# Rescheduling of the DLRM tower kernel: product banks swapped, tail chunks rebalanced, transposes and weight splits moved between phases

A Trainium2 kernel in raw Bass, reviewed for correctness before it was run.

## The reference

~~~python
import numpy as np
import jax
import jax.numpy as jnp
def _softmax(x, axis=-1):
    return jax.nn.softmax(x, axis=axis)
def _gelu(x):
    return jax.nn.gelu(x, approximate=True)
def _silu(x):
    return jax.nn.silu(x)
def _sigmoid(x):
    return jax.nn.sigmoid(x)
def _layernorm(x, axis=-1, eps=1e-05):
    m = jnp.mean(x, axis=axis, keepdims=True)
    v = jnp.var(x, axis=axis, keepdims=True)
    return (x - m) / jnp.sqrt(v + eps)
def _scatter_add(tgt, idx, src, axis=0):
    return tgt.at[idx].add(src)
def _segment_sum(src, seg, n):
    return jax.ops.segment_sum(src, seg, n)
kernel_name = 'mk_dlrm_tower_d1_rec_r8_b48892'
def setup_inputs(seed: int=0):
    np.random.seed(seed)
    _w = jnp.asarray
    def _rec_inputs():
        import jax
        import jax.numpy as jnp
        _tk = jax.random.key(seed)
        ids = jnp.stack([jax.random.randint(jax.random.fold_in(_tk, 200 + f), (2048,), 0, v, jnp.int32) for f, v in enumerate([1000, 1000, 12500, 1250, 12500, 1250, 125000, 1000, 1000, 1250, 1000, 1250, 1000, 1000, 1000, 1250, 1000, 1000, 12500, 12500, 1000, 12500, 1000, 12500, 1250, 12500])], axis=1)
        tbl_0 = 0.05 * jax.random.normal(jax.random.fold_in(_tk, 500 + 0), (1000, 128), jnp.float32)
        tbl_1 = 0.05 * jax.random.normal(jax.random.fold_in(_tk, 500 + 1), (1000, 128), jnp.float32)
        tbl_2 = 0.05 * jax.random.normal(jax.random.fold_in(_tk, 500 + 2), (12500, 128), jnp.float32)
        tbl_3 = 0.05 * jax.random.normal(jax.random.fold_in(_tk, 500 + 3), (1250, 128), jnp.float32)
        tbl_4 = 0.05 * jax.random.normal(jax.random.fold_in(_tk, 500 + 4), (12500, 128), jnp.float32)
        tbl_5 = 0.05 * jax.random.normal(jax.random.fold_in(_tk, 500 + 5), (1250, 128), jnp.float32)
        tbl_6 = 0.05 * jax.random.normal(jax.random.fold_in(_tk, 500 + 6), (125000, 128), jnp.float32)
        tbl_7 = 0.05 * jax.random.normal(jax.random.fold_in(_tk, 500 + 7), (1000, 128), jnp.float32)
        tbl_8 = 0.05 * jax.random.normal(jax.random.fold_in(_tk, 500 + 8), (1000, 128), jnp.float32)
        tbl_9 = 0.05 * jax.random.normal(jax.random.fold_in(_tk, 500 + 9), (1250, 128), jnp.float32)
        tbl_10 = 0.05 * jax.random.normal(jax.random.fold_in(_tk, 500 + 10), (1000, 128), jnp.float32)
        tbl_11 = 0.05 * jax.random.normal(jax.random.fold_in(_tk, 500 + 11), (1250, 128), jnp.float32)
        tbl_12 = 0.05 * jax.random.normal(jax.random.fold_in(_tk, 500 + 12), (1000, 128), jnp.float32)
        tbl_13 = 0.05 * jax.random.normal(jax.random.fold_in(_tk, 500 + 13), (1000, 128), jnp.float32)
        tbl_14 = 0.05 * jax.random.normal(jax.random.fold_in(_tk, 500 + 14), (1000, 128), jnp.float32)
        tbl_15 = 0.05 * jax.random.normal(jax.random.fold_in(_tk, 500 + 15), (1250, 128), jnp.float32)
        tbl_16 = 0.05 * jax.random.normal(jax.random.fold_in(_tk, 500 + 16), (1000, 128), jnp.float32)
        tbl_17 = 0.05 * jax.random.normal(jax.random.fold_in(_tk, 500 + 17), (1000, 128), jnp.float32)
        tbl_18 = 0.05 * jax.random.normal(jax.random.fold_in(_tk, 500 + 18), (12500, 128), jnp.float32)
        tbl_19 = 0.05 * jax.random.normal(jax.random.fold_in(_tk, 500 + 19), (12500, 128), jnp.float32)
        tbl_20 = 0.05 * jax.random.normal(jax.random.fold_in(_tk, 500 + 20), (1000, 128), jnp.float32)
        tbl_21 = 0.05 * jax.random.normal(jax.random.fold_in(_tk, 500 + 21), (12500, 128), jnp.float32)
        tbl_22 = 0.05 * jax.random.normal(jax.random.fold_in(_tk, 500 + 22), (1000, 128), jnp.float32)
        tbl_23 = 0.05 * jax.random.normal(jax.random.fold_in(_tk, 500 + 23), (12500, 128), jnp.float32)
        tbl_24 = 0.05 * jax.random.normal(jax.random.fold_in(_tk, 500 + 24), (1250, 128), jnp.float32)
        tbl_25 = 0.05 * jax.random.normal(jax.random.fold_in(_tk, 500 + 25), (12500, 128), jnp.float32)
        _rk = jax.random.fold_in(_tk, 7)
        r_dense_features = -0.000292821 + 1.00034 * jax.random.normal(jax.random.fold_in(_rk, 101), (2048, 128), jnp.float32)
        W_top1 = 0.0405887 * jax.random.normal(jax.random.fold_in(_tk, 801), (607, 512), jnp.float32)
        W_top2 = 0.0441942 * jax.random.normal(jax.random.fold_in(_tk, 802), (512, 256), jnp.float32)
        W_top3 = 0.0625 * jax.random.normal(jax.random.fold_in(_tk, 803), (256, 1), jnp.float32)
        b_top1 = jnp.zeros((512,), jnp.float32)
        b_top2 = jnp.zeros((256,), jnp.float32)
        return (r_dense_features, ids, tbl_0, tbl_1, tbl_2, tbl_3, tbl_4, tbl_5, tbl_6, tbl_7, tbl_8, tbl_9, tbl_10, tbl_11, tbl_12, tbl_13, tbl_14, tbl_15, tbl_16, tbl_17, tbl_18, tbl_19, tbl_20, tbl_21, tbl_22, tbl_23, tbl_24, tbl_25, W_top1, b_top1, W_top2, b_top2, W_top3)
    r_dense_features, ids, tbl_0, tbl_1, tbl_2, tbl_3, tbl_4, tbl_5, tbl_6, tbl_7, tbl_8, tbl_9, tbl_10, tbl_11, tbl_12, tbl_13, tbl_14, tbl_15, tbl_16, tbl_17, tbl_18, tbl_19, tbl_20, tbl_21, tbl_22, tbl_23, tbl_24, tbl_25, W_top1, b_top1, W_top2, b_top2, W_top3 = _rec_inputs()
    def _L0_rec_setup():
        import jax, jax.numpy as jnp
        import numpy as np
        F = 26
        _TRIU_I, _TRIU_J = np.triu_indices(F + 1, k=1)
        key = jax.random.key(seed)
        k1, k2 = jax.random.split(key)
        B, D = (4096, 128)
        dense_features = jax.random.normal(k1, (B, D), dtype=jnp.float32)
        sparse_features = jax.random.normal(k2, (B, F, D), dtype=jnp.float32)
        return {'dense_features': dense_features, 'sparse_features': sparse_features}
    _L0_rec_all = _L0_rec_setup()
    _L0_rec_in = {k: v for k, v in _L0_rec_all.items() if k in ()}
    del _L0_rec_all
    return {'r_dense_features': r_dense_features, 'ids': ids, 'tbl_0': tbl_0, 'tbl_1': tbl_1, 'tbl_2': tbl_2, 'tbl_3': tbl_3, 'tbl_4': tbl_4, 'tbl_5': tbl_5, 'tbl_6': tbl_6, 'tbl_7': tbl_7, 'tbl_8': tbl_8, 'tbl_9': tbl_9, 'tbl_10': tbl_10, 'tbl_11': tbl_11, 'tbl_12': tbl_12, 'tbl_13': tbl_13, 'tbl_14': tbl_14, 'tbl_15': tbl_15, 'tbl_16': tbl_16, 'tbl_17': tbl_17, 'tbl_18': tbl_18, 'tbl_19': tbl_19, 'tbl_20': tbl_20, 'tbl_21': tbl_21, 'tbl_22': tbl_22, 'tbl_23': tbl_23, 'tbl_24': tbl_24, 'tbl_25': tbl_25, 'W_top1': W_top1, 'b_top1': b_top1, 'W_top2': W_top2, 'b_top2': b_top2, 'W_top3': W_top3}
def reference(r_dense_features, ids, tbl_0, tbl_1, tbl_2, tbl_3, tbl_4, tbl_5, tbl_6, tbl_7, tbl_8, tbl_9, tbl_10, tbl_11, tbl_12, tbl_13, tbl_14, tbl_15, tbl_16, tbl_17, tbl_18, tbl_19, tbl_20, tbl_21, tbl_22, tbl_23, tbl_24, tbl_25, W_top1, b_top1, W_top2, b_top2, W_top3):
    import jax
    import jax.numpy as jnp
    def _L0_rec_ref(dense_features, sparse_features):
        import jax, jax.numpy as jnp
        import numpy as np
        F = 26
        _TRIU_I, _TRIU_J = np.triu_indices(F + 1, k=1)
        combined = jnp.concatenate([dense_features[:, None, :], sparse_features], axis=1)
        interactions = jnp.einsum('bfd,bgd->bfg', combined, combined)
        interactions_flat = interactions[:, _TRIU_I, _TRIU_J]
        return jnp.concatenate([dense_features, interactions_flat], axis=1)
    e = jnp.stack([tbl_0[ids[:, 0]], tbl_1[ids[:, 1]], tbl_2[ids[:, 2]], tbl_3[ids[:, 3]], tbl_4[ids[:, 4]], tbl_5[ids[:, 5]], tbl_6[ids[:, 6]], tbl_7[ids[:, 7]], tbl_8[ids[:, 8]], tbl_9[ids[:, 9]], tbl_10[ids[:, 10]], tbl_11[ids[:, 11]], tbl_12[ids[:, 12]], tbl_13[ids[:, 13]], tbl_14[ids[:, 14]], tbl_15[ids[:, 15]], tbl_16[ids[:, 16]], tbl_17[ids[:, 17]], tbl_18[ids[:, 18]], tbl_19[ids[:, 19]], tbl_20[ids[:, 20]], tbl_21[ids[:, 21]], tbl_22[ids[:, 22]], tbl_23[ids[:, 23]], tbl_24[ids[:, 24]], tbl_25[ids[:, 25]]], axis=1)
    z = _L0_rec_ref(r_dense_features, e)
    z = z.reshape(z.shape[0], -1)
    h = jnp.concatenate([z, r_dense_features], axis=1)
    h = jnp.maximum(h @ W_top1 + b_top1, 0.0)
    h = jnp.maximum(h @ W_top2 + b_top2, 0.0)
    y = h @ W_top3
    return y
_drawn_inputs = setup_inputs
def setup_inputs(seed=0):
    import zlib
    import numpy as np
    out = dict(_drawn_inputs(seed))
    spreads = {'b_top1': (0.0, 0.1), 'b_top2': (0.0, 0.1)}
    factors = {}
    for name, (base, spread) in spreads.items():
        noise = np.random.default_rng([zlib.crc32(name.encode()), seed]).standard_normal(out[name].shape)
        drawn = base * np.exp(spread * noise) if base else spread * noise
        out[name] = jnp.asarray(drawn.astype(out[name].dtype))
    for name, factor in factors.items():
        out[name] = (out[name] * factor).astype(out[name].dtype)
    return out
~~~

## The kernel before

This version passed the check below.

~~~python
from contextlib import ExitStack
import concourse.bass as bass
from concourse import mybir
F32 = mybir.dt.float32
F16 = mybir.dt.float16
F32R = mybir.dt.float32r
I32 = mybir.dt.int32
ALU = mybir.AluOpType
ACT = mybir.ActivationFunctionType
P = 128
BATCH, D = 2048, 128
VOCAB = [1000, 1000, 12500, 1250, 12500, 1250, 125000, 1000, 1000, 1250, 1000, 1250, 1000,
         1000, 1000, 1250, 1000, 1000, 12500, 12500, 1000, 12500, 1000, 12500, 1250, 12500]
H1, H2 = 512, 256
SLOTS = len(VOCAB) + 1
COLS = SLOTS - 1
PAIRS = SLOTS * COLS // 2
PAIR_START = [c * COLS - c * (c - 1) // 2 for c in range(COLS)]
PICKED = [12, 13, 14, 16, 17, 22]
NX = len(PICKED)
ROWS = 1000
VP, VQ = 125, ROWS // 125
assert all(VOCAB[f] == ROWS for f in PICKED)
HI, LO = 0, 1
BATCHES = [(0, 1, 4), (4, 1, 4), (8, 1, 4), (12, 4, 2), (19, 1, 4), (24, 1, 3)]
NB = len(BATCHES)
HB = NB // 2
assert NB % 2 == 0
ARRIVING = [s + k * step for s, step, count in BATCHES for k in range(count)]
PLACE = [sum(x[2] for x in BATCHES[:b]) for b in range(NB)]
NG = len(ARRIVING) - 1
assert sorted(ARRIVING + [f + 1 for f in PICKED]) == list(range(SLOTS))
TILES = BATCH // P
TP = 2
PHASES = TILES // TP
NS = TP * P
RING = 4
ROUNDS = TILES // RING
assert RING == 2 * TP
GT = P // 4
GROUPS = TP * GT
PITCH = 32
KZ = PAIRS // 3
M1, M2 = H1 // P, H2 // P
PIECES = NX + 4
U_Z, U_ZT, U_H1, U_H2 = 0, 4, 6, 8
USES = 9
V, S = 0, 1
EMPTIER = [S, V, S, V, V, V, S, S, S]
CHUNKS = [range(0, 4), range(0), range(4, 6), range(6, 7), range(7, 8), range(8, 9)]
assert len(CHUNKS) == NX
FIRST_TILE = [range(0), range(0), range(0, 1), range(1, 3), range(3, 5), range(5, 6)]
SECOND_TILE = [range(0, 1), range(1, 3), range(3, 4), range(4, 5), range(5, 6)]
SECOND_AT_START = [range(0)] * 4 + [range(NB)]
assert len(FIRST_TILE) == NX
def even(batches):
    return [b for b in batches if b % 2 == 0]
def odd(batches):
    return [b for b in batches if b % 2 == 1]
def emptied(engine, uses):
    return sum(e == engine for e in EMPTIER[:uses])
def dlrm_tower(nc, dense, ids, tables, w1_in, b1_in, w2_in, b2_in, w3_in, out):
    with ExitStack() as ctx:
        def sb(name, shape, dt):
            return ctx.enter_context(nc.sbuf_tensor(name, shape, dt))
        def psum(name, shape):
            return ctx.enter_context(nc.psum_tensor(name, shape, F32))
        def sem(name):
            return ctx.enter_context(nc.semaphore(name))
        ident = sb("ident", [P, P], F32)
        ident16 = sb("ident16", [P, P], F16)
        vocab_i = sb("vocab_i", [P, VQ], I32)
        vocab_f = sb("vocab_f", [P, VQ], F32)
        ids_all = sb("ids_all", [P, TILES, len(VOCAB)], I32)
        ids16 = sb("ids16", [P, NX, TILES], F16)
        ids_phase = sb("ids_phase", [P, NX, TP], F16)
        ids_tile = sb("ids_tile", [P, RING, len(VOCAB)], I32)
        arrived = sb("arrived", [P, RING, NG + 1, D], F32)
        cols = sb("cols", [P, TP, P, PITCH], F32)
        pairs = sb("pairs", [GROUPS, 4, PAIRS], F32)
        ids_wide = sb("ids_wide", [P, 2, NS], F16)
        onehot = sb("onehot", [P, 2, VQ, NS], F32R)
        table = sb("table", [P, NX, 2, VQ * D], F32R)
        h1_full = sb("h1_full", [P, M1, NS], F32)
        h2 = sb("h2", [P, M2, NS], F32)
        w1 = sb("w1", [P, 2, 4, M1, P], F32R)
        w2 = sb("w2", [P, 2, M1, M2, P], F32R)
        with nc.sbuf_tensor("prod", [P, COLS, GROUPS], F32) as prod:
            pass
        h1 = sb("h1", [P, 2, M1, NS], F32R)
        with nc.sbuf_tensor("raw", [P, 2, VQ * D], F32) as raw:
            pass
        pairs_t = sb("pairs_t", [P, 2, 3, NS], F32R)
        dense_t = sb("dense_t", [P, 2, NS], F32R)
        w3 = sb("w3", [P, M2], F32)
        b1 = sb("b1", [P, M1], F32)
        b2 = sb("b2", [P, M2], F32)
        y_all = sb("y_all", [P, TILES], F32)
        ps_ids = psum("ps_ids", [P, NS])
        ps_pick_y = psum("ps_pick_y", [P, 2, NS])
        ps_pick, ps_y = ps_pick_y[:, 0, :], ps_pick_y[:, 1, 0:TP]
        ps_tr = psum("ps_tr", [P, 2, 4 * P])
        ps_prod = psum("ps_prod", [P, 4, 4, P])
        s_raw = [sem("s_raw0"), sem("s_raw1")]
        s_sum = sem("s_sum")
        s_hi = sem("s_hi")
        s_lo = sem("s_lo")
        s_ids = sem("s_ids")
        s_ids16 = sem("s_ids16")
        s_ident = sem("s_ident")
        s_ident0 = sem("s_ident0")
        s_const = sem("s_const")
        s_small = sem("s_small")
        s_zero = sem("s_zero")
        s_phase = sem("s_phase")
        s_idt = [sem(f"s_idt{k}") for k in range(RING)]
        s_dense = [sem(f"s_dense{k}") for k in range(RING)]
        s_rows = [sem(f"s_rows{k}") for k in range(RING)]
        s_wide_ps = sem("s_wide_ps")
        s_wide = sem("s_wide")
        s_onehot = sem("s_onehot")
        s_pick = sem("s_pick")
        s_picked = sem("s_picked")
        s_tr = sem("s_tr")
        s_cols = [sem("s_cols_v"), sem("s_cols_s")]
        s_prod_ps = sem("s_prod_ps")
        s_prod = [sem("s_prod_v"), sem("s_prod_s")]
        s_dense_hi = sem("s_dense_hi")
        s_dense_lo = sem("s_dense_lo")
        s_pairs_hi = sem("s_pairs_hi")
        s_h1_hi = sem("s_h1_hi")
        s_h1_lo = sem("s_h1_lo")
        s_tail_ps = sem("s_tail_ps")
        s_tail = [sem("s_tail_v"), sem("s_tail_s")]
        s_y_ps = sem("s_y_ps")
        s_y = sem("s_y")
        s_turn = sem("s_turn")
        s_turn_pe = sem("s_turn_pe")
        s_out = sem("s_out")
        ids_rows = ids.rearrange("(p t) f -> p t f", t=TILES)
        dense_rows = dense.rearrange("(p t) d -> p t d", t=TILES)
        def batch_columns(t, b):
            s0, step, count = BATCHES[b]
            return cols[:, t, :, s0:s0 + (count - 1) * step + 1:step].rearrange("d p s -> d s p")
        def empty_batch(engine, copy, me, n, t, b):
            count = BATCHES[b][2]
            engine.wait_ge(s_tr, (n * TP + t) * NB + b + 1)
            copy(batch_columns(t, b), ps_tr[:, b % 2, 0:count * P].rearrange("d (s p) -> d s p", s=count)
                 ).then_inc(s_cols[me], 1)
        def empty_products(copy, t, h, done):
            b = 2 * (h % 2)
            g = t * GT + 8 * h
            for j in range(4):
                at = slice(32 * j, 32 * j + 32)
                for_j = ps_prod[at, b:b + 2, :, j * COLS:(j + 1) * COLS].rearrange("r b g c -> r (b g) c")
                last = copy(prod[at, :, g:g + 8].rearrange("r c g -> r g c"), for_j)
            last.then_inc(done, 1)
        def empty_pairs(copy, u, done):
            for c in range(8 * u, min(8 * u + 8, COLS)):
                half = slice(GROUPS * (c % 2), GROUPS * (c % 2) + GROUPS)
                bank = ps_prod[half, u % 4, (c % 8) // 2].rearrange("g (j r) -> g j r", j=4)
                start, n = PAIR_START[c], COLS - c
                last = copy(pairs[:, :, start:start + n], bank[:, :, c + 1:SLOTS])
            last.then_inc(done, 1)
        def pair_rows(u):
            thirds = range(2) if u == U_ZT else range(2, 3)
            bank = ps_prod[0:KZ, u % 4].rearrange("k a b -> k (a b)")[:, 0:len(thirds) * NS]
            return thirds, bank.rearrange("k (z j g) -> k z j g", z=len(thirds), j=4)
        def pair_part(part, thirds):
            dst = pairs_t[0:KZ, part, thirds[0]:thirds[-1] + 1, :]
            return dst.rearrange("k z (g j) -> k z j g", j=4)
        def piece(i):
            buf = raw[:, i % 2, :]
            if i < NX:
                return buf[0:VP], table[0:VP, i, HI, :], table[0:VP, i, LO, :]
            if i < NX + 3:
                k0, count, rows = [(0, 1, P), (1, 2, KZ), (3, 1, KZ)][i - NX]
                src = buf[0:rows, 0:count * H1].rearrange("p (k j m) -> p k m j", k=count, m=M1)
                return src, w1[0:rows, HI, k0:k0 + count], w1[0:rows, LO, k0:k0 + count]
            src = buf.rearrange("p (k j m) -> p k m j", k=M1, m=M2)
            return src, w2[:, HI], w2[:, LO]
        block = ctx.enter_context(nc.Block())
        @block.sync
        def _(sp):
            sp.dma_start(ids_all[:], ids_rows).then_inc(s_ids, 16)
            def load_tile(r, k, first):
                if not first:
                    sp.wait_ge(s_rows[k], 16 * NG * r)
                sp.dma_start(ids_tile[:, k, :], ids_rows[:, bass.ds(r * RING + k, 1), :].rearrange("p a f -> p (a f)")
                             ).then_inc(s_idt[k], 16)
                if not first:
                    sp.wait_ge(s_tr, (r - 1) * RING * NB + (k + 1) * NB)
                sp.dma_start(arrived[:, k, 0, :], dense_rows[:, bass.ds(r * RING + k, 1), :].rearrange("p a d -> p (a d)")
                             ).then_inc(s_dense[k], 16)
            def load_piece(i):
                if i >= 2:
                    sp.wait_ge(s_lo, i - 1)
                buf = raw[:, i % 2, :]
                if i < NX:
                    sp.dma_start(buf[0:VP], tables[PICKED[i]].rearrange("(p q) d -> p (q d)", q=VQ)
                                 ).then_inc(s_raw[i % 2], 16)
                elif i == NX:
                    sp.dma_start(buf[:, 0:H1], w1_in[0:D, :]).then_inc(s_raw[i % 2], 16)
                    sp.dma_start(buf[:, H1:2 * H1], w1_in[D + PAIRS:, :]).then_inc(s_raw[i % 2], 16)
                elif i < NX + 3:
                    k0, count = [(0, 2), (2, 1)][i - NX - 1]
                    sp.dma_start(buf[0:KZ, 0:count * H1].rearrange("p (k h) -> p k h", k=count),
                                 w1_in[D + k0 * KZ:D + (k0 + count) * KZ, :].rearrange("(k p) h -> p k h", p=KZ)
                                 ).then_inc(s_raw[i % 2], 16)
                else:
                    sp.dma_start(buf, w2_in.rearrange("(p m) h -> p (m h)", m=M1)).then_inc(s_raw[i % 2], 16)
            load_tile(0, 0, True)
            load_piece(0)
            load_tile(0, 1, True)
            sp.dma_start(w3[:], w3_in.rearrange("(p m) o -> p (m o)", m=M2)).then_inc(s_small, 16)
            sp.dma_start(b1[:], b1_in.rearrange("(p m) -> p m", m=M1)).then_inc(s_small, 16)
            sp.dma_start(b2[:], b2_in.rearrange("(p m) -> p m", m=M2)).then_inc(s_small, 16)
            for i in range(1, PIECES):
                load_piece(i)
                if i < RING - 1:
                    load_tile(0, i + 1, True)
            with sp.Fori(1, ROUNDS) as r:
                for k in range(RING):
                    load_tile(r, k, False)
            sp.wait_ge(s_y, PHASES)
            sp.dma_start(out.rearrange("(p t) o -> p (t o)", t=TILES), y_all[:]).then_inc(s_out, 16)
            sp.wait_ge(s_out, 16)
        @block.gpsimd
        def _(pool):
            nc.gpsimd.memset(ident[:], 0.0).then_inc(s_ident0, 1)
            pool.wait_ge(s_ident0, 1)
            nc.gpsimd.affine_select(out=ident[:], in_=ident[:], compare_op=ALU.not_equal, fill=1.0, base=0,
                                    pattern=[[-1, P]], channel_multiplier=1).then_inc(s_ident, 1)
            nc.gpsimd.iota(vocab_i[:], pattern=[[1, VQ]], base=0, channel_multiplier=VQ).then_inc(s_ident, 1)
            def gather_tile(r, k, first):
                pool.wait_ge(s_idt[k], 16 * (r + 1))
                if not first:
                    pool.wait_ge(s_tr, (r - 1) * RING * NB + (k + 1) * NB)
                    pool.sem_inc(s_turn, 1)
                for a in range(1, NG + 1):
                    f = ARRIVING[a] - 1
                    pool.indirect_dma_start(arrived[:, k, a, :], None, tables[f],
                                            bass.IndirectOffsetOnAxis(ids_tile[:, k, f:f + 1], 0)
                                            ).then_inc(s_rows[k], 16)
            for k in range(RING):
                gather_tile(0, k, True)
            with pool.Fori(1, ROUNDS) as r:
                for k in range(RING):
                    gather_tile(r, k, False)
        @block.tensor
        def _(pe):
            def spread_ids(n, i):
                if i == 0:
                    pe.wait_ge(s_phase, n + 1)
                if not (isinstance(n, int) and n == 0 and i == 0):
                    pe.wait_ge(s_wide, n * NX + i)
                for t in range(TP):
                    last = nc.tensor.matmul(ps_ids[:, t * P:(t + 1) * P],
                                            ids_phase[:, i, t:t + 1].to_broadcast([P, P]), ident16[:],
                                            start=True, stop=True)
                last.then_inc(s_wide_ps, 1)
            def pick_rows(n, i, first):
                pe.wait_ge(s_onehot, (n * NX + i + 1) * VQ)
                if not (first and i == 0):
                    pe.wait_ge(s_picked, n * NX + i)
                if first:
                    pe.wait_ge(s_lo, i + 1)
                if i == 0 and not (isinstance(n, int) and n < 2):
                    pe.wait_ge(s_y, n - 1)
                for q in range(VQ):
                    for part in (HI, LO):
                        last = nc.tensor.matmul(ps_pick, table[0:VP, i, part, q * D:(q + 1) * D],
                                                onehot[0:VP, i % 2, q, :],
                                                start=(q == 0 and part == 0), stop=(q == VQ - 1 and part == LO))
                last.then_inc(s_pick, 1)
            def transpose_batch(r, q, t, b):
                k = q * TP + t
                if b == 0:
                    pe.wait_ge(s_rows[k], 16 * NG * (r + 1))
                    pe.wait_ge(s_dense[k], 16 * (r + 1))
                if not (isinstance(r, int) and r == 0 and k == 0 and b < 2):
                    pe.wait_ge(s_cols[b % 2], (r * RING + k) * HB + b // 2)
                for s in range(BATCHES[b][2]):
                    last = nc.tensor.transpose(ps_tr[:, b % 2, s * P:(s + 1) * P],
                                               arrived[:, k, PLACE[b] + s, :], ident[:])
                last.then_inc(s_tr, 1)
            def multiply_tile(r, q, t, first):
                n = 2 * r + q
                for e in (V, S):
                    pe.wait_ge(s_cols[e], (n * TP + t + 1) * HB)
                if t == 0:
                    pe.wait_ge(s_picked, (n + 1) * NX)
                    if first:
                        pe.wait_ge(s_zero, 1)
                    else:
                        pe.wait_ge(s_tail[V], n * emptied(V, USES))
                        pe.wait_ge(s_tail[S], n * emptied(S, USES))
                for h in range(4):
                    if not (first and t == 0 and h < 2):
                        pe.wait_ge(s_prod[h % 2], (n * TP + t) * 2 + h // 2)
                    for g in range(8):
                        s = 4 * (8 * h + g)
                        dst = ps_prod[:, 2 * (h % 2) + g // 4, g % 4, 0:4 * COLS]
                        last = nc.tensor.matmul(dst, cols[:, t, s:s + 4, :].rearrange("d p s -> d (p s)"),
                                                cols[:, t, s:s + 4, 0:COLS], start=True, stop=True)
                    last.then_inc(s_prod_ps, 1)
                    if t == 0:
                        for b in (SECOND_AT_START if first else SECOND_TILE)[h + 1]:
                            transpose_batch(r, q, 1, b)
            def layer(dst, weights, inputs):
                parts = [(HI, HI), (HI, LO), (LO, HI)]
                for k, (w, x) in enumerate(zip(weights, inputs)):
                    for a, b in parts:
                        last = nc.tensor.matmul(dst, w[:, a], x[:, b], start=(k == 0 and (a, b) == parts[0]),
                                                stop=(k == len(inputs) - 1 and (a, b) == parts[-1]))
                return last
            def tail(n, chunk):
                base = [n * emptied(e, USES) for e in (V, S)]
                for u in CHUNKS[chunk]:
                    bank = ps_prod[:, u % 4].rearrange("p a b -> p (a b)")
                    if u >= 4:
                        e = EMPTIER[u - 4]
                        pe.wait_ge(s_tail[e], base[e] + emptied(e, u - 3))
                    if u == U_Z:
                        pe.wait_ge(s_prod[0], (n + 1) * TP * 2)
                        pe.wait_ge(s_prod[1], (n + 1) * TP * 2)
                    if u in (U_ZT, U_H1):
                        pe.wait_ge(s_tail[V], base[V] + emptied(V, u))
                        pe.wait_ge(s_tail[S], base[S] + emptied(S, u))
                    if U_ZT <= u < U_H1:
                        pe.sem_inc(s_turn_pe, 1)
                    if u == U_H1:
                        pe.wait_ge(s_dense_lo, n + 1)
                    if u == U_H2:
                        pe.wait_ge(s_h1_lo, (n + 1) * M1)
                    if u < U_ZT:
                        for c in range(8 * u, min(8 * u + 8, COLS), 2):
                            last = nc.tensor.transpose(ps_prod[:, u % 4, (c % 8) // 2, :],
                                                       prod[:, c:c + 2, :].rearrange("r c g -> r (c g)"), ident[:])
                    elif u < U_H1:
                        thirds, dst = pair_rows(u)
                        for z, k in enumerate(thirds):
                            for j in range(4):
                                last = nc.tensor.transpose(dst[:, z, j, :], pairs[:, j, k * KZ:(k + 1) * KZ],
                                                           ident[0:GROUPS, 0:GROUPS])
                    elif u < U_H2:
                        for z in range(2):
                            m = 2 * (u - U_H1) + z
                            last = layer(bank[:, z * NS:(z + 1) * NS],
                                         [w1[:, :, 0, m, :]] + [w1[0:KZ, :, k + 1, m, :] for k in range(3)],
                                         [dense_t[:]] + [pairs_t[0:KZ, :, k, :] for k in range(3)])
                    else:
                        for m in range(M2):
                            last = layer(bank[:, m * NS:(m + 1) * NS],
                                         [w2[:, :, k, m, :] for k in range(M1)], [h1[:, :, k, :] for k in range(M1)])
                    last.then_inc(s_tail_ps, 1)
            def third_layer(n):
                pe.wait_ge(s_tail[S], (n + 1) * emptied(S, USES))
                if not (isinstance(n, int) and n == 0):
                    pe.wait_ge(s_y, n)
                for t in range(TP):
                    for k in range(M2):
                        last = nc.tensor.matmul(ps_y[:, t:t + 1], h2[:, k, t * P:(t + 1) * P], w3[:, k:k + 1],
                                                start=(k == 0), stop=(k == M2 - 1))
                last.then_inc(s_y_ps, 1)
            def picks(r, q, first):
                n = 2 * r + q
                for i in range(NX):
                    if i + 2 < NX:
                        spread_ids(n, i + 2)
                    pick_rows(n, i, first)
                    for b in FIRST_TILE[i]:
                        transpose_batch(r, q, 0, b)
                    if not first:
                        tail(n - 1, i)
            def tiles(r, q, first, last):
                n = 2 * r + q
                for t in range(TP):
                    if not last:
                        spread_ids(n + 1, t)
                    if t == 0:
                        for b in (SECOND_AT_START if first else SECOND_TILE)[0]:
                            transpose_batch(r, q, 1, b)
                    multiply_tile(r, q, t, first)
                    if t == 0 and not first:
                        third_layer(n - 1)
            pe.wait_ge(s_const, 2)
            spread_ids(0, 0)
            spread_ids(0, 1)
            picks(0, 0, True)
            tiles(0, 0, True, False)
            pe.wait_ge(s_small, 16 * 3)
            pe.wait_ge(s_lo, PIECES)
            picks(0, 1, False)
            with pe.Fori(1, ROUNDS) as r:
                tiles(r - 1, 1, False, False)
                picks(r, 0, False)
                tiles(r, 0, False, False)
                picks(r, 1, False)
            tiles(ROUNDS - 1, 1, False, True)
            for chunk in range(len(CHUNKS)):
                tail(PHASES - 1, chunk)
            third_layer(PHASES - 1)
        @block.vector
        def _(dve):
            copy = nc.vector.tensor_copy
            def one_hot(n, i, first):
                for q in range(VQ):
                    if q == 0:
                        dve.wait_ge(s_wide, n * NX + i + 1)
                        if not (first and i < 2):
                            dve.wait_ge(s_pick, n * NX + i - 1)
                    nc.vector.tensor_scalar(onehot[0:VP, i % 2, q, :], ids_wide[0:VP, i % 2, :],
                                            vocab_f[0:VP, q:q + 1], None, ALU.is_equal).then_inc(s_onehot, 1)
            def split_piece(i):
                src, hi, lo = piece(i)
                if i == NX:
                    dve.wait_ge(s_raw[i % 2], 16 * (i // 2 + 2))
                    nc.vector.tensor_tensor(raw[:, i % 2, 0:H1], raw[:, i % 2, 0:H1], raw[:, i % 2, H1:2 * H1],
                                            ALU.add).then_inc(s_sum, 1)
                dve.wait_ge(s_hi, i + 1)
                nc.vector.tensor_tensor(lo, src, hi.bitcast(F32), ALU.subtract).then_inc(s_lo, 1)
            def empty_tail(n, chunk):
                for u in CHUNKS[chunk]:
                    bank = ps_prod[:, u % 4].rearrange("p g c -> p (g c)")
                    if U_H1 <= u < U_H2:
                        for m in range(2 * (u - U_H1), 2 * (u - U_H1) + 2):
                            dve.wait_ge(s_h1_hi, n * M1 + m + 1)
                            nc.vector.tensor_tensor(h1[:, LO, m, :], h1_full[:, m, :], h1[:, HI, m, :].bitcast(F32),
                                                    ALU.subtract).then_inc(s_h1_lo, 1)
                    if EMPTIER[u] != V:
                        continue
                    dve.wait_ge(s_tail_ps, n * USES + u + 1)
                    if u < U_ZT:
                        empty_pairs(copy, u, s_tail[V])
                    else:
                        thirds, src = pair_rows(u)
                        dve.wait_ge(s_pairs_hi, n * 2 + (u - U_ZT) + 1)
                        for z, k in enumerate(thirds):
                            last = nc.vector.tensor_tensor(pair_part(LO, [k])[:, 0], src[:, z],
                                                           pair_part(HI, [k])[:, 0].bitcast(F32), ALU.subtract)
                        last.then_inc(s_tail[V], 1)
            def empty_results(n):
                dve.wait_ge(s_y_ps, n + 1)
                copy(y_all[:, bass.ds(n * TP, TP)], ps_y).then_inc(s_y, 1)
            def stage_ids(n):
                if not (isinstance(n, int) and n == 0):
                    dve.wait_ge(s_wide_ps, n * NX)
                copy(ids_phase[:], ids16[:, :, bass.ds(n * TP, TP)]).then_inc(s_phase, 1)
            def picks(n, first):
                for i in range(NX):
                    if first and 0 < i < NX - 1:
                        split_piece(i + 1)
                    if i + 2 < NX:
                        one_hot(n, i + 2, first)
                    for b in even(FIRST_TILE[i]):
                        empty_batch(dve, copy, V, n, 0, b)
                    if not first:
                        empty_tail(n - 1, i)
                if first:
                    for i in range(NX, PIECES):
                        split_piece(i)
            def tiles(n, first, last):
                second = SECOND_AT_START if first else SECOND_TILE
                if not last:
                    stage_ids(n + 1)
                for b in even(second[0]):
                    empty_batch(dve, copy, V, n, 1, b)
                for t in range(TP):
                    for h in (0, 2):
                        dve.wait_ge(s_prod_ps, n * TP * 4 + 4 * t + h + 1)
                        empty_products(copy, t, h, s_prod[0])
                        if t == 0:
                            for b in even(second[h + 1]) + even(second[h + 2]):
                                empty_batch(dve, copy, V, n, 1, b)
                        if not first and (t, h) == (1, 0):
                            empty_results(n - 1)
                        if not last and (t, h) in ((0, 2), (1, 0)):
                            one_hot(n + 1, t, False)
                dve.wait_ge(s_dense_hi, n + 1)
                nc.vector.tensor_tensor(dense_t[:, LO].rearrange("d (t p) -> d t p", t=TP), cols[:, :, :, 0],
                                        dense_t[:, HI].bitcast(F32).rearrange("d (t p) -> d t p", t=TP),
                                        ALU.subtract).then_inc(s_dense_lo, 1)
            dve.wait_ge(s_ident, 2)
            copy(ident16[:], ident[:]).then_inc(s_const, 1)
            nc.vector.memset(cols[:, :, :, SLOTS:PITCH], 0.0).then_inc(s_zero, 1)
            copy(vocab_f[:], vocab_i[:]).then_inc(s_const, 1)
            dve.wait_ge(s_ids, 16)
            for i, f in enumerate(PICKED):
                copy(ids16[:, i, :], ids_all[:, :, f]).then_inc(s_ids16, 1)
            dve.wait_ge(s_ids16, NX)
            dve.wait_ge(s_const, 2)
            dve.wait_ge(s_small, 16 * 3)
            stage_ids(0)
            split_piece(0)
            one_hot(0, 0, True)
            split_piece(1)
            one_hot(0, 1, True)
            picks(0, True)
            tiles(0, True, False)
            picks(1, False)
            with dve.Fori(2, PHASES) as n:
                tiles(n - 1, False, False)
                picks(n, False)
            tiles(PHASES - 1, False, True)
            for chunk in range(len(CHUNKS)):
                empty_tail(PHASES - 1, chunk)
            empty_results(PHASES - 1)
        @block.scalar
        def _(act):
            copy = nc.scalar.copy
            def widen(n, i, first):
                act.wait_ge(s_wide_ps, n * NX + i + 1)
                if not (first and i < 2):
                    act.wait_ge(s_onehot, (n * NX + i - 1) * VQ)
                copy(ids_wide[:, i % 2, :], ps_ids[:]).then_inc(s_wide, 1)
            def split_piece(i):
                src, hi, lo = piece(i)
                if i == NX:
                    act.wait_ge(s_sum, 1)
                else:
                    act.wait_ge(s_raw[i % 2], 16 * (i // 2 + 1 + (i > NX and (i - NX) % 2 == 0)))
                copy(hi, src).then_inc(s_hi, 1)
            def empty_tail(n, chunk):
                for u in CHUNKS[chunk]:
                    bank = ps_prod[:, u % 4].rearrange("p g c -> p (g c)")
                    if U_ZT <= u < U_H1:
                        thirds, src = pair_rows(u)
                        act.wait_ge(s_tail_ps, n * USES + u + 1)
                        for z, k in enumerate(thirds):
                            last = copy(pair_part(HI, [k])[:, 0], src[:, z])
                        last.then_inc(s_pairs_hi, 1)
                    if EMPTIER[u] != S:
                        continue
                    act.wait_ge(s_tail_ps, n * USES + u + 1)
                    if u < U_ZT:
                        empty_pairs(copy, u, s_tail[S])
                    elif u == U_H2:
                        for m in range(M2):
                            last = nc.scalar.activation(h2[:, m, :], bank[:, m * NS:(m + 1) * NS], ACT.Relu,
                                                        bias=b2[:, m:m + 1])
                        last.then_inc(s_tail[S], 1)
                    else:
                        tiles = range(2 * (u - U_H1), 2 * (u - U_H1) + 2)
                        for z, m in enumerate(tiles):
                            last = nc.scalar.activation(h1_full[:, m, :], bank[:, z * NS:(z + 1) * NS], ACT.Relu,
                                                        bias=b1[:, m:m + 1])
                        last.then_inc(s_tail[S], 1)
                        act.wait_ge(s_tail[S], n * emptied(S, USES) + emptied(S, u + 1))
                        for m in tiles:
                            copy(h1[:, HI, m, :], h1_full[:, m, :]).then_inc(s_h1_hi, 1)
            def picks(n, first):
                for i in range(NX):
                    if first and 0 < i < NX - 1:
                        split_piece(i + 1)
                    if i + 2 < NX:
                        widen(n, i + 2, first)
                    act.wait_ge(s_pick, n * NX + i + 1)
                    copy(cols[:, :, :, PICKED[i] + 1], ps_pick.rearrange("d (t p) -> d t p", t=TP)
                         ).then_inc(s_picked, 1)
                    for b in odd(FIRST_TILE[i]):
                        empty_batch(act, copy, S, n, 0, b)
                    if not first:
                        empty_tail(n - 1, i)
                if first:
                    for i in range(NX, PIECES):
                        split_piece(i)
            def tiles(n, first, last):
                second = SECOND_AT_START if first else SECOND_TILE
                for t in range(TP):
                    if not last:
                        widen(n + 1, t, False)
                    for b in odd(second[0]) if t == 0 else ():
                        empty_batch(act, copy, S, n, 1, b)
                    for h in range(4):
                        if h % 2:
                            act.wait_ge(s_prod_ps, n * TP * 4 + 4 * t + h + 1)
                            empty_products(copy, t, h, s_prod[1])
                        if t == 0:
                            for b in odd(second[h + 1]):
                                empty_batch(act, copy, S, n, 1, b)
                if first:
                    act.wait_ge(s_lo, PIECES)
                copy(dense_t[:, HI].rearrange("d (t p) -> d t p", t=TP), cols[:, :, :, 0]).then_inc(s_dense_hi, 1)
            act.wait_ge(s_small, 16 * 3)
            split_piece(0)
            widen(0, 0, True)
            split_piece(1)
            widen(0, 1, True)
            picks(0, True)
            tiles(0, True, False)
            picks(1, False)
            with act.Fori(2, PHASES) as n:
                tiles(n - 1, False, False)
                picks(n, False)
            tiles(PHASES - 1, False, True)
            for chunk in range(len(CHUNKS)):
                empty_tail(PHASES - 1, chunk)
def kernel(**inputs):
    import numpy as _np
    import concourse.bacc as _bacc
    from concourse import mybir as _mybir
    from concourse.bass_utils import run_bass_kernel_spmd as _run
    nc = _bacc.Bacc("TRN2", target_bir_lowering=False, num_devices=1)
    arrays, args = {}, {}
    names = ["r_dense_features", "ids"] + [f"tbl_{f}" for f in range(len(VOCAB))]
    for name in names + ["W_top1", "b_top1", "W_top2", "b_top2", "W_top3"]:
        a = _np.ascontiguousarray(inputs[name])
        arrays[f"in_{name}_dram"] = a
        args[name] = nc.dram_tensor(f"in_{name}_dram", a.shape, _mybir.dt.from_np(a.dtype), kind="ExternalInput").ap()
    out = nc.dram_tensor("out_0_dram", (BATCH, 1), F32, kind="ExternalOutput").ap()
    dlrm_tower(nc, args["r_dense_features"], args["ids"], [args[f"tbl_{f}"] for f in range(len(VOCAB))],
               args["W_top1"], args["b_top1"], args["W_top2"], args["b_top2"], args["W_top3"], out)
    r = _run(nc, [arrays], core_ids=[0])
    return r.results[0]["out_0_dram"]
~~~

## The change

The change smooths the work of the three compute engines. Products of even `h` move to PSUM banks 2 and 3, so a phase can start multiplying while ScalarE still empties the second layer from bank 0. Pair transposes are spread over two pick steps, and the batches of both tiles are re-dealt among the steps. The first and last phases take their second-tile batches late, and the first phase defers the last two weight splits into its multiply stage.

~~~diff
--- before.py
+++ after.py
@@ -46,13 +46,14 @@
 U_Z, U_ZT, U_H1, U_H2 = 0, 4, 6, 8
 USES = 9
 V, S = 0, 1
 EMPTIER = [S, V, S, V, V, V, S, S, S]
-CHUNKS = [range(0, 4), range(0), range(4, 6), range(6, 7), range(7, 8), range(8, 9)]
+CHUNKS = [range(0, 2), range(2, 4), range(4, 6), range(6, 7), range(7, 8), range(8, 9)]
 assert len(CHUNKS) == NX
-FIRST_TILE = [range(0), range(0), range(0, 1), range(1, 3), range(3, 5), range(5, 6)]
-SECOND_TILE = [range(0, 1), range(1, 3), range(3, 4), range(4, 5), range(5, 6)]
-SECOND_AT_START = [range(0)] * 4 + [range(NB)]
+FIRST_TILE = [range(0), range(0), range(0, 1), range(1, 3), range(3, 4), range(4, 6)]
+FIRST_AT_START = [range(0)] * (NX - 1) + [range(NB)]
+SECOND_TILE = [range(0, 1), range(1, 3), range(3, 5), range(5, 6), range(0)]
+SECOND_LATE = [range(0)] * 4 + [range(NB)]
 assert len(FIRST_TILE) == NX
 def even(batches):
     return [b for b in batches if b % 2 == 0]
 def odd(batches):
@@ -147,9 +148,9 @@
             engine.wait_ge(s_tr, (n * TP + t) * NB + b + 1)
             copy(batch_columns(t, b), ps_tr[:, b % 2, 0:count * P].rearrange("d (s p) -> d s p", s=count)
                  ).then_inc(s_cols[me], 1)
         def empty_products(copy, t, h, done):
-            b = 2 * (h % 2)
+            b = 2 - 2 * (h % 2)
             g = t * GT + 8 * h
             for j in range(4):
                 at = slice(32 * j, 32 * j + 32)
                 for_j = ps_prod[at, b:b + 2, :, j * COLS:(j + 1) * COLS].rearrange("r b g c -> r (b g) c")
@@ -283,9 +284,9 @@
                 for s in range(BATCHES[b][2]):
                     last = nc.tensor.transpose(ps_tr[:, b % 2, s * P:(s + 1) * P],
                                                arrived[:, k, PLACE[b] + s, :], ident[:])
                 last.then_inc(s_tr, 1)
-            def multiply_tile(r, q, t, first):
+            def multiply_tile(r, q, t, first, last):
                 n = 2 * r + q
                 for e in (V, S):
                     pe.wait_ge(s_cols[e], (n * TP + t + 1) * HB)
                 if t == 0:
@@ -293,20 +294,22 @@
                     if first:
                         pe.wait_ge(s_zero, 1)
                     else:
                         pe.wait_ge(s_tail[V], n * emptied(V, USES))
+                        pe.wait_ge(s_tail[S], n * emptied(S, USES) - 1)
+                for h in range(4):
+                    if not first and t == 0 and h == 1:
                         pe.wait_ge(s_tail[S], n * emptied(S, USES))
-                for h in range(4):
                     if not (first and t == 0 and h < 2):
                         pe.wait_ge(s_prod[h % 2], (n * TP + t) * 2 + h // 2)
                     for g in range(8):
                         s = 4 * (8 * h + g)
-                        dst = ps_prod[:, 2 * (h % 2) + g // 4, g % 4, 0:4 * COLS]
+                        dst = ps_prod[:, 2 - 2 * (h % 2) + g // 4, g % 4, 0:4 * COLS]
                         last = nc.tensor.matmul(dst, cols[:, t, s:s + 4, :].rearrange("d p s -> d (p s)"),
                                                 cols[:, t, s:s + 4, 0:COLS], start=True, stop=True)
                     last.then_inc(s_prod_ps, 1)
                     if t == 0:
-                        for b in (SECOND_AT_START if first else SECOND_TILE)[h + 1]:
+                        for b in (SECOND_LATE if first or last else SECOND_TILE)[h + 1]:
                             transpose_batch(r, q, 1, b)
             def layer(dst, weights, inputs):
                 parts = [(HI, HI), (HI, LO), (LO, HI)]
                 for k, (w, x) in enumerate(zip(weights, inputs)):
@@ -368,9 +371,9 @@
                 for i in range(NX):
                     if i + 2 < NX:
                         spread_ids(n, i + 2)
                     pick_rows(n, i, first)
-                    for b in FIRST_TILE[i]:
+                    for b in (FIRST_AT_START if first else FIRST_TILE)[i]:
                         transpose_batch(r, q, 0, b)
                     if not first:
                         tail(n - 1, i)
             def tiles(r, q, first, last):
@@ -378,11 +381,11 @@
                 for t in range(TP):
                     if not last:
                         spread_ids(n + 1, t)
                     if t == 0:
-                        for b in (SECOND_AT_START if first else SECOND_TILE)[0]:
+                        for b in (SECOND_LATE if first or last else SECOND_TILE)[0]:
                             transpose_batch(r, q, 1, b)
-                    multiply_tile(r, q, t, first)
+                    multiply_tile(r, q, t, first, last)
                     if t == 0 and not first:
                         third_layer(n - 1)
             pe.wait_ge(s_const, 2)
             spread_ids(0, 0)
@@ -448,21 +451,22 @@
                     dve.wait_ge(s_wide_ps, n * NX)
                 copy(ids_phase[:], ids16[:, :, bass.ds(n * TP, TP)]).then_inc(s_phase, 1)
             def picks(n, first):
                 for i in range(NX):
-                    if first and 0 < i < NX - 1:
+                    if first and i > 0:
                         split_piece(i + 1)
-                    if i + 2 < NX:
+                    if i + 2 < NX and i != 2:
                         one_hot(n, i + 2, first)
-                    for b in even(FIRST_TILE[i]):
+                    for b in even((FIRST_AT_START if first else FIRST_TILE)[i]):
                         empty_batch(dve, copy, V, n, 0, b)
                     if not first:
                         empty_tail(n - 1, i)
+                    if i + 2 < NX and i == 2:
+                        one_hot(n, i + 2, first)
                 if first:
-                    for i in range(NX, PIECES):
-                        split_piece(i)
+                    split_piece(NX + 1)
             def tiles(n, first, last):
-                second = SECOND_AT_START if first else SECOND_TILE
+                second = SECOND_LATE if first or last else SECOND_TILE
                 if not last:
                     stage_ids(n + 1)
                 for b in even(second[0]):
                     empty_batch(dve, copy, V, n, 1, b)
@@ -474,8 +478,10 @@
                             for b in even(second[h + 1]) + even(second[h + 2]):
                                 empty_batch(dve, copy, V, n, 1, b)
                         if not first and (t, h) == (1, 0):
                             empty_results(n - 1)
+                        if first and h == 2:
+                            split_piece(NX + 2 + t)
                         if not last and (t, h) in ((0, 2), (1, 0)):
                             one_hot(n + 1, t, False)
                 dve.wait_ge(s_dense_hi, n + 1)
                 nc.vector.tensor_tensor(dense_t[:, LO].rearrange("d (t p) -> d t p", t=TP), cols[:, :, :, 0],
@@ -550,24 +556,23 @@
                         for m in tiles:
                             copy(h1[:, HI, m, :], h1_full[:, m, :]).then_inc(s_h1_hi, 1)
             def picks(n, first):
                 for i in range(NX):
-                    if first and 0 < i < NX - 1:
+                    if first and i > 0:
                         split_piece(i + 1)
                     if i + 2 < NX:
                         widen(n, i + 2, first)
                     act.wait_ge(s_pick, n * NX + i + 1)
                     copy(cols[:, :, :, PICKED[i] + 1], ps_pick.rearrange("d (t p) -> d t p", t=TP)
                          ).then_inc(s_picked, 1)
-                    for b in odd(FIRST_TILE[i]):
+                    for b in odd((FIRST_AT_START if first else FIRST_TILE)[i]):
                         empty_batch(act, copy, S, n, 0, b)
                     if not first:
                         empty_tail(n - 1, i)
                 if first:
-                    for i in range(NX, PIECES):
-                        split_piece(i)
+                    split_piece(NX + 1)
             def tiles(n, first, last):
-                second = SECOND_AT_START if first else SECOND_TILE
+                second = SECOND_LATE if first or last else SECOND_TILE
                 for t in range(TP):
                     if not last:
                         widen(n + 1, t, False)
                     for b in odd(second[0]) if t == 0 else ():
@@ -575,8 +580,10 @@
                     for h in range(4):
                         if h % 2:
                             act.wait_ge(s_prod_ps, n * TP * 4 + 4 * t + h + 1)
                             empty_products(copy, t, h, s_prod[1])
+                        if first and h == 3:
+                            split_piece(NX + 2 + t)
                         if t == 0:
                             for b in odd(second[h + 1]):
                                 empty_batch(act, copy, S, n, 1, b)
                 if first:
~~~

## The check

The check is the build for the chip, then a run in the instruction-level simulator with its race detector on. The run must end, and the outputs must be finite and agree with the reference within bounds. The ways it can end:

A. it passes
B. a data race: two accesses to the same memory (SBUF, PSUM or DRAM) that nothing orders, a PSUM bank conflict among them
C. a semaphore race: a wait that different increments can meet, or an increment or clear that is not ordered with a wait and can change what the wait sees
D. deadlock or hang: instructions wait on each other for ever, whether the build finds the cycle, the simulator stops, or the run times out
E. NaN or inf turns up in an output or on the way
F. wrong values: finite, but they differ from the reference by more than the check allows
G. a read of memory that was never written or still holds another tile's data, or an access out of bounds
H. the build refuses the kernel: no space, an operand or instruction that the hardware rules do not allow, or a check of the builder such as low-precision accumulation
I. the chip stops the program with an error

## The review, before the run

**Least trusted: `multiply_tile(r, q, t, first, last)`.** The new parameter `last` shares its name with a local. The inner loop runs `last = nc.tensor.matmul(dst, ...)`, then `last.then_inc(s_prod_ps, 1)`. Only after that is `(SECOND_LATE if first or last else SECOND_TILE)[h + 1]` evaluated. By then `last` is the matmul's instruction object, which is truthy unless its class says otherwise. TensorE therefore takes `SECOND_LATE` in every phase. VectorE and ScalarE compute `second` in their own `tiles`, where `last` is still the boolean, and take `SECOND_TILE` in the middle phases. TensorE's own `tiles` also still sees the boolean, so it issues `SECOND_TILE[0]`, batch 0, up front.

**Phase 0.** `first` is true, so all engines agree on `SECOND_LATE`.

**Phase 1** (first trip of `Fori(1, ROUNDS)`, n=1, t=0). Three tiles have been transposed, so `s_tr` = 18.
- TensorE transposes batch 0 of tile 1, making `s_tr` = 19, then multiplies h=0. `SECOND_LATE[1]` is empty, so batches 1 and 2 are not issued.
- ScalarE at h=0 runs `odd(second[1])` = [1]. `empty_batch` waits for `s_tr` >= (1·2+1)·6+1+1 = 20. It has not yet reached `empty_products` for h=1.
- VectorE empties h=0, making `s_prod[0]` = 5, then waits for batch 2 at `s_tr` >= 21.
- TensorE passes h=1 (`s_prod[1]` >= 4) and h=2 (`s_prod[0]` >= 5). At h=3 it waits for `s_prod[1]` >= 2·2+1 = 5, which only ScalarE's h=1 emptying can give.
- Batch 1 is due only after h=3. TensorE waits for ScalarE and ScalarE waits for TensorE. GpSimd and SP cannot raise either count.

Without that cycle, batch 0 would be transposed twice, giving seven `s_tr` increments for the tile.

**Checked and safe**
- Bank swap: the matmul's `dst` and `empty_products` both use `2 - 2 * (h % 2)`. Even `h` is emptied by VectorE and odd `h` by ScalarE, matching `s_prod[h % 2]`.
- Relaxed wait: ScalarE's tail order is u=0, 2, 6, 7, 8. `n * emptied(S, USES) - 1` covers u=6 and u=7, in banks 2 and 3. Only u=8, in bank 0, may be pending, and h=1 waits for it. This satisfies the bank-separation rule of the Trainium skill's PSUM page.
- `prod` aliases `h1`: VectorE may now write `prod` before u=8 is emptied. `s_prod_ps` comes from a matmul issued after those that read `h1`, and matmuls complete in program order (the skill's TensorE page).
- `raw` aliases `pairs_t` and `dense_t`: pieces 8 and 9 are split in `tiles(0)`. ScalarE's `act.wait_ge(s_lo, PIECES)` still precedes the first `dense_t` write, and `pairs_t` follows.
- Piece counts: piece 6 waits for 80, piece 7 for 64, piece 8 for 96 and piece 9 for 80. These equal 16 times the DMAs issued into that half. SP needs `s_lo` >= 8 for piece 9, reached when piece 7 is split.
- Splits in phase 0: ScalarE's piece 8 copy needs nothing from VectorE's batches, so it cannot block batch 1.
- `CHUNKS`: u=2 and u=3 finish in step 1, and u=4 waits for both emptiers. `one_hot(n, 4)` after the tail still precedes `pick_rows(n, 4)`, and the one-hot order is kept.
- `FIRST_AT_START` and `FIRST_TILE`: the three engines choose alike, and each list covers batches 0 to 5 once.
- `ps_y` shares a bank with `ps_pick`; the `s_y` and `s_picked` waits are unchanged.
- Numerics, shapes and dtypes are untouched. No name of the removed `SECOND_AT_START` remains.

Nothing before phase 1 looks unordered, so the stall should come first.

A 3%, B 1%, C 0.5%, D 93%, E 0.3%, F 1%, G 0.5%, H 0.5%, I 0.2%.

Forecast: D

## The result

The version deadlocked.

~~~text
DeadlockException: Deadlock detected!
simulate(): machine quiescent with 39 timeline(s) still parked — deadlock:
  core 0 I-1318: parked on DeviceAcquire { device: Engine { engine: PE, component: WAIT_STAGE }, role: OTHER, parts: DeviceParts { mask: 65535, mode: 0 } }
  core 0 I-1318: parked on SemWait { wait: SyncWait { sync_type: semaphore, id: 135, ant_name: Some("s_prod_s"), wait_mode: sem_ge_reg, wait_value: None, wait_reg: Some("PE_tmp_1306") }, receive_overhead_ns: 29 }
  core 0 I-1319: parked on DeviceAcquire { device: Engine { engine: PE, component: WAIT_STAGE }, role: OTHER, parts: DeviceParts { mask: 65535, mode: 0 } }
  core 0 I-1320: parked on DeviceAcquire { device: Engine { engine: PE, component: WAIT_STAGE }, role: OTHER, parts: DeviceParts { mask: 65535, mode: 0 } }
  core 0 I-1321: parked on DeviceAcquire { device: Engine { engine: PE, component: WAIT_STAGE }, role: OTHER, parts: DeviceParts { mask: 65535, mode: 0 } }
  core 0 I-1322: parked on DeviceAcquire { device: Engine { engine: PE, component: WAIT_STAGE }, role: OTHER, parts: DeviceParts { mask: 65535, mode: 0 } }
  core 0 I-1323: parked on DeviceAcquire { device: Engine { engine: PE, component: WAIT_STAGE }, role: OTHER, parts: DeviceParts { mask: 65535, mode: 0 } }
  core 0 I-1324: parked on DeviceAcquire { device: Engine { engine: PE, component: WAIT_STAGE }, role: OTHER, parts: DeviceParts { mask: 65535, mode: 0 } }
  core 0 I-1325: parked on DeviceAcquire { device: Engine { engine: PE, component: WAIT_STAGE }, role: OTHER, parts: DeviceParts { mask: 65535, mode: 0 } }
  core 0 I-2717: parked on SemWait { wait: SyncWait { sync_type: semaphore, id: 130, ant_name: Some("s_tr"), wait_mode: sem_ge_reg, wait_value: None, wait_reg: Some("DVE_tmp_2714") }, receive_overhead_ns: 7 }
  core 0 I-2719: parked on DeviceAcquire { device: Engine { engine: DVE, component: WAIT_STAGE }, role: OTHER, parts: DeviceParts { mask: 65535, mode: 0 } }
  core 0 I-3139: parked on SemWait { wait: SyncWait { sync_type: semaphore, id: 130, ant_name: Some("s_tr"), wait_mode: sem_ge_reg, wait_value: None, wait_reg: Some("Activation_tmp_3136") }, receive_overhead_ns: 8 }
  core 0 I-3394: parked on SemWait { wait: SyncWait { sync_type: semaphore, id: 130, ant_name: Some("s_tr"), wait_mode: sem_ge_reg, wait_value: None, wait_reg: Some("SP_tmp_152") }, receive_overhead_ns: 0 }
  core 0 I-3430: parked on DeviceAcquire { device: Engine { engine: Activation, component: WAIT_STAGE }, role: OTHER, parts: DeviceParts { mask: 65535, mode: 0 } }
[cut]
~~~

## The repair

A later version passed the same check. Against the failing version:

~~~diff
--- before.py
+++ after.py
@@ -285,7 +285,7 @@
                     last = nc.tensor.transpose(ps_tr[:, b % 2, s * P:(s + 1) * P],
                                                arrived[:, k, PLACE[b] + s, :], ident[:])
                 last.then_inc(s_tr, 1)
-            def multiply_tile(r, q, t, first, last):
+            def multiply_tile(r, q, t, first, second):
                 n = 2 * r + q
                 for e in (V, S):
                     pe.wait_ge(s_cols[e], (n * TP + t + 1) * HB)
@@ -308,7 +308,7 @@
                                                 cols[:, t, s:s + 4, 0:COLS], start=True, stop=True)
                     last.then_inc(s_prod_ps, 1)
                     if t == 0:
-                        for b in (SECOND_LATE if first or last else SECOND_TILE)[h + 1]:
+                        for b in second[h + 1]:
                             transpose_batch(r, q, 1, b)
             def layer(dst, weights, inputs):
                 parts = [(HI, HI), (HI, LO), (LO, HI)]
@@ -378,13 +378,14 @@
                         tail(n - 1, i)
             def tiles(r, q, first, last):
                 n = 2 * r + q
+                second = SECOND_LATE if first or last else SECOND_TILE
                 for t in range(TP):
                     if not last:
                         spread_ids(n + 1, t)
                     if t == 0:
-                        for b in (SECOND_LATE if first or last else SECOND_TILE)[0]:
+                        for b in second[0]:
                             transpose_batch(r, q, 1, b)
-                    multiply_tile(r, q, t, first, last)
+                    multiply_tile(r, q, t, first, second)
                     if t == 0 and not first:
                         third_layer(n - 1)
             pe.wait_ge(s_const, 2)
~~~

## Which parts matter

Each of these was run through the same check:

- only the part of the repair at lines 288 to 288 (from `def multiply_tile(r, q, t, first, last):`) of the failing version: deadlocked, as before
- only the part of the repair at lines 381 to 381 (from `for t in range(TP):`) of the failing version: deadlocked, as before
- the repair without its part at lines 311 to 311 (from `for b in (SECOND_LATE if first or last else SECOND_TILE)[h + 1]:`) of the failing version: deadlocked, as before

## Why

**The fault.** `multiply_tile(r, q, t, first, last)` takes `last` as a flag. Its own loop then runs `last = nc.tensor.matmul(dst, ...)` and overwrites the flag. Only after `last.then_inc(s_prod_ps, 1)` does it choose the schedule: `for b in (SECOND_LATE if first or last else SECOND_TILE)[h + 1]:`. By then `last` is an instruction object, which Python takes as true, so this line reads `SECOND_LATE` in every phase. The `tiles` functions of VectorE and ScalarE choose `second` while `last` is still the flag, and get `SECOND_TILE` in every middle phase.

**Order of events.** The first middle phase is n = 1, the `tiles(r - 1, 1, False, False)` of the first `Fori` trip, at t = 0.

- TensorE issues batch 0 of the second tile before `multiply_tile`, which brings `s_tr` to 3·6 + 1 = 19.
- After h = 0, `SECOND_LATE[1]` is empty, so no batch follows. The same holds after h = 1 and h = 2.
- TensorE passes h = 1, which needs `s_prod[1]` >= 4; phase 0 gave 4. It passes h = 2, which needs `s_prod[0]` >= 5; VectorE's h = 0 emptying gives that.
- At h = 3 TensorE waits for `s_prod[1]` >= (1·2 + 0)·2 + 1 = 5. In its code this wait comes before the `SECOND_LATE[4]` loop, which holds all remaining batches.
- ScalarE at h = 0 takes `odd(second[1])`, batch 1, and waits for `s_tr` >= 20. In its code this comes before `empty_products(copy, t, h, s_prod[1])` of h = 1, the step that would make `s_prod[1]` 5.
- VectorE, after emptying h = 0, waits for batch 2, `s_tr` >= 21.

So TensorE waits for ScalarE's h = 1 emptying, and ScalarE waits for a batch that TensorE issues only after its h = 3 wait. The report shows the same set: PE parked on `s_prod_s`, and DVE and Activation parked on `s_tr`. SP is also parked on `s_tr`. That fits its reload of ring slot 3, which needs 24, and makes it a victim of the cycle.

**The repair.** The decisive change is at line 311, where the schedule is read as `second[h + 1]`, a name the matmul loop never rebinds. The repair without that part still deadlocked.

The renamed parameter, the `second = ...` line in `tiles` and the changed call supply that name. The parameter change alone and the part at line 381 alone each deadlocked, because line 311 still read the rebound `last`. Line 311 alone should fail as an undefined name, not run.

Reading `second[0]` in `tiles` is tidying: `tiles` never rebinds `last`, so the old expression gave the same list there. Renaming only the matmul's local inside `multiply_tile` should also suffice, not run.

This is a cure. All three engines now choose from the same two flags, and the later version passed the whole check. That run also shows that the bank swap, the relaxed `s_tail[S]` wait, the new chunks and the moved splits are not at fault.

**Not settled.** The report prints registers in place of the awaited values, so 5, 20 and 21 and the trip are counted from the code. That the instruction object is truthy is inferred from the stall and from the run without line 311.

## On a chip

The fault would hang a chip too, because in the emitted instruction streams the increments that TensorE and ScalarE wait for come from instructions placed behind each other's waits. The Trainium skill's page on debugging hangs lists an unsatisfiable set of semaphore waits as a cause of hangs; the cycle itself rests on the code, and no chip run is shown.

## The review in hindsight

The review was right in letter and cause. The deciding step was to ask what `last` holds at the moment the schedule is chosen: "By then `last` is the matmul's instruction object, which is truthy unless its class says otherwise." It then compared TensorE's list with the one VectorE and ScalarE use in the same phase. It counted `s_tr` to 19 and `s_prod[1]` to 4, against the waits for 20 and 5.

The report matches that prediction: PE on `s_prod_s`, DVE and Activation on `s_tr`. The items it listed as safe agree with the passing run of the repaired version, which keeps them all. No real flaw shows; the doubt over truthiness was fairly marked and is consistent with the run without line 311.

## What to carry to other kernels

When a change adds a parameter to a kernel-building function, search its body for assignments to the same name, above all habitual locals such as `last` that hold the latest instruction. When several engines each choose a schedule from flags, evaluate the choice per engine at the exact line where it is read, for a first, a middle and a last phase. If the lists differ in any phase, count the semaphores there: one engine may wait for work that another has put behind its own wait.
